# Router ranking phase: new order of token-group pairs, one more group moved to the sign path, comparison buffers re-homed, slot arithmetic shortened

A Trainium2 kernel in raw Bass, reviewed for correctness before it was run.

## The reference

~~~python
import numpy as np
import jax
import jax.numpy as jnp
def _softmax(x, axis=-1):
    return jax.nn.softmax(x, axis=axis)
def _gelu(x):
    return jax.nn.gelu(x, approximate=True)
def _silu(x):
    return jax.nn.silu(x)
def _sigmoid(x):
    return jax.nn.sigmoid(x)
def _layernorm(x, axis=-1, eps=1e-05):
    m = jnp.mean(x, axis=axis, keepdims=True)
    v = jnp.var(x, axis=axis, keepdims=True)
    return (x - m) / jnp.sqrt(v + eps)
def _scatter_add(tgt, idx, src, axis=0):
    return tgt.at[idx].add(src)
def _segment_sum(src, seg, n):
    return jax.ops.segment_sum(src, seg, n)
kernel_name = 'mk_vit_tower_d1_tok_img768_r4_cad461'
def setup_inputs(seed: int=0):
    np.random.seed(seed)
    _w = jnp.asarray
    def _rec_inputs():
        import jax
        import jax.numpy as jnp
        _rk = jax.random.key(seed)
        x = -0.00016672 + 0.999947 * jax.random.normal(jax.random.fold_in(_rk, 1), (64, 3, 96, 96), jnp.float32)
        return x
    x = _rec_inputs()
    def _L0_tok_setup():
        import jax, jax.numpy as jnp
        import numpy as np
        B, C, H, W = (64, 3, 96, 96)
        P = 16
        NH, NW = (H // P, W // P)
        N = NH * NW
        PATCH_DIM = C * P * P
        DIM = 192
        def _layernorm(x, g, b, eps=1e-05):
            mu = jnp.mean(x, axis=-1, keepdims=True)
            var = jnp.var(x, axis=-1, keepdims=True)
            return (x - mu) * jax.lax.rsqrt(var + eps) * g + b
        key = jax.random.key(seed)
        ks = jax.random.split(key, 8)
        img = jax.random.normal(ks[0], (B, C, H, W), dtype=jnp.float32)
        ln1_g = jnp.ones((PATCH_DIM,), jnp.float32)
        ln1_b = jnp.zeros((PATCH_DIM,), jnp.float32)
        W_lin = jax.random.normal(ks[1], (PATCH_DIM, DIM), jnp.float32) / np.sqrt(PATCH_DIM)
        b_lin = jnp.zeros((DIM,), jnp.float32)
        ln2_g = jnp.ones((DIM,), jnp.float32)
        ln2_b = jnp.zeros((DIM,), jnp.float32)
        pos_embedding = jax.random.normal(ks[2], (1, N + 1, DIM), jnp.float32)
        cls_token = jax.random.normal(ks[3], (1, 1, DIM), jnp.float32)
        return {'img': img, 'ln1_g': ln1_g, 'ln1_b': ln1_b, 'W_lin': W_lin, 'b_lin': b_lin, 'ln2_g': ln2_g, 'ln2_b': ln2_b, 'pos_embedding': pos_embedding, 'cls_token': cls_token}
    _L0_tok_all = _L0_tok_setup()
    _L0_tok_in = {k: v for k, v in _L0_tok_all.items() if k in ('ln1_g', 'ln1_b', 'W_lin', 'b_lin', 'ln2_g', 'ln2_b', 'pos_embedding', 'cls_token')}
    del _L0_tok_all
    def _L0_attn_setup():
        import jax, jax.numpy as jnp
        import numpy as np
        B, T, D = (2, 512, 192)
        H, K, V = (8, 64, 96)
        F = 32
        def positional_features(positions, feature_size, seq_length):
            nb = feature_size // 2
            pow_rate = np.exp(np.log(seq_length + 1) / nb).astype(np.float32)
            center_widths = pow_rate ** jnp.arange(1, nb + 1, dtype=jnp.float32) - 1.0
            emb = (center_widths[None, :] > jnp.abs(positions)[:, None]).astype(jnp.float32)
            return jnp.concatenate([emb, jnp.sign(positions)[:, None] * emb], axis=-1)
        def relative_shift(x):
            b, h, t1, t2 = x.shape
            x = jnp.pad(x, ((0, 0), (0, 0), (0, 0), (1, 0)))
            x = x.reshape(b, h, t2 + 1, t1)[:, :, 1:, :].reshape(b, h, t1, t2)
            return x[..., :(t2 + 1) // 2]
        key = jax.random.key(seed)
        ks = jax.random.split(key, 9)
        w = lambda k, shape: jax.random.normal(k, shape, jnp.float32) * 0.02
        return {'x': jax.random.normal(ks[0], (B, T, D), jnp.float32), 'Wq': w(ks[1], (D, H * K)), 'Wk': w(ks[2], (D, H * K)), 'Wv': w(ks[3], (D, H * V)), 'Wrk': w(ks[4], (F, H * K)), 'r_w_bias': w(ks[5], (H, K)), 'r_r_bias': w(ks[6], (H, K)), 'Wo': w(ks[7], (H * V, D)), 'bo': jnp.zeros((D,), jnp.float32)}
    _L0_attn_all = _L0_attn_setup()
    _L0_attn_in = {k: v for k, v in _L0_attn_all.items() if k in ('Wq', 'Wk', 'Wv', 'Wrk', 'r_w_bias', 'r_r_bias', 'Wo', 'bo')}
    del _L0_attn_all
    def _L0_ffn_setup():
        import jax, jax.numpy as jnp
        import numpy as np
        DIM = 192
        NUM_EXPERTS = 8
        TOP_K = 2
        MLP_RATIO = 4
        CAPACITY_RATIO = 1.25
        key = jax.random.key(seed)
        ks = jax.random.split(key, 6)
        B, N, C = (16, 256, DIM)
        H = MLP_RATIO * C
        s_in = 1.0 / np.sqrt(C)
        s_h = 1.0 / np.sqrt(H)
        return {'x': jax.random.normal(ks[0], (B, N, C), dtype=jnp.float32), 'Wg': jax.random.normal(ks[1], (C, NUM_EXPERTS), dtype=jnp.float32) * s_in, 'W1': jax.random.normal(ks[2], (NUM_EXPERTS, C, H), dtype=jnp.float32) * s_in, 'b1': jnp.zeros((NUM_EXPERTS, H), dtype=jnp.float32), 'W2': jax.random.normal(ks[3], (NUM_EXPERTS, H, C), dtype=jnp.float32) * s_h, 'b2': jnp.zeros((NUM_EXPERTS, C), dtype=jnp.float32)}
    _L0_ffn_all = _L0_ffn_setup()
    _L0_ffn_in = {k: v for k, v in _L0_ffn_all.items() if k in ('Wg', 'W1', 'b1', 'W2', 'b2')}
    del _L0_ffn_all
    return {'x': x, 'L0_tok_ln1_g': _L0_tok_in['ln1_g'], 'L0_tok_ln1_b': _L0_tok_in['ln1_b'], 'L0_tok_W_lin': _L0_tok_in['W_lin'], 'L0_tok_b_lin': _L0_tok_in['b_lin'], 'L0_tok_ln2_g': _L0_tok_in['ln2_g'], 'L0_tok_ln2_b': _L0_tok_in['ln2_b'], 'L0_tok_pos_embedding': _L0_tok_in['pos_embedding'], 'L0_tok_cls_token': _L0_tok_in['cls_token'], 'L0_attn_Wq': _L0_attn_in['Wq'], 'L0_attn_Wk': _L0_attn_in['Wk'], 'L0_attn_Wv': _L0_attn_in['Wv'], 'L0_attn_Wrk': _L0_attn_in['Wrk'], 'L0_attn_r_w_bias': _L0_attn_in['r_w_bias'], 'L0_attn_r_r_bias': _L0_attn_in['r_r_bias'], 'L0_attn_Wo': _L0_attn_in['Wo'], 'L0_attn_bo': _L0_attn_in['bo'], 'L0_ffn_Wg': _L0_ffn_in['Wg'], 'L0_ffn_W1': _L0_ffn_in['W1'], 'L0_ffn_b1': _L0_ffn_in['b1'], 'L0_ffn_W2': _L0_ffn_in['W2'], 'L0_ffn_b2': _L0_ffn_in['b2']}
def reference(x, L0_tok_ln1_g, L0_tok_ln1_b, L0_tok_W_lin, L0_tok_b_lin, L0_tok_ln2_g, L0_tok_ln2_b, L0_tok_pos_embedding, L0_tok_cls_token, L0_attn_Wq, L0_attn_Wk, L0_attn_Wv, L0_attn_Wrk, L0_attn_r_w_bias, L0_attn_r_r_bias, L0_attn_Wo, L0_attn_bo, L0_ffn_Wg, L0_ffn_W1, L0_ffn_b1, L0_ffn_W2, L0_ffn_b2):
    import jax
    import jax.numpy as jnp
    def _L0_tok_ref(img, ln1_g, ln1_b, W_lin, b_lin, ln2_g, ln2_b, pos_embedding, cls_token):
        import jax, jax.numpy as jnp
        import numpy as np
        B, C, H, W = (64, 3, 96, 96)
        P = 16
        NH, NW = (H // P, W // P)
        N = NH * NW
        PATCH_DIM = C * P * P
        DIM = 192
        def _layernorm(x, g, b, eps=1e-05):
            mu = jnp.mean(x, axis=-1, keepdims=True)
            var = jnp.var(x, axis=-1, keepdims=True)
            return (x - mu) * jax.lax.rsqrt(var + eps) * g + b
        b = img.shape[0]
        x = img.reshape(b, C, NH, P, NW, P)
        x = jnp.transpose(x, (0, 2, 4, 3, 5, 1))
        x = x.reshape(b, N, PATCH_DIM)
        x = _layernorm(x, ln1_g, ln1_b)
        x = jnp.einsum('bnp,pd->bnd', x, W_lin) + b_lin
        x = _layernorm(x, ln2_g, ln2_b)
        cls = jnp.broadcast_to(cls_token, (b, 1, DIM))
        x = jnp.concatenate([cls, x], axis=1)
        x = x + pos_embedding[:, :N + 1]
        return x
    def _L0_attn_ref(x, Wq, Wk, Wv, Wrk, r_w_bias, r_r_bias, Wo, bo):
        import jax, jax.numpy as jnp
        import numpy as np
        B, T, D = (2, 512, 192)
        H, K, V = (8, 64, 96)
        F = 32
        def positional_features(positions, feature_size, seq_length):
            nb = feature_size // 2
            pow_rate = np.exp(np.log(seq_length + 1) / nb).astype(np.float32)
            center_widths = pow_rate ** jnp.arange(1, nb + 1, dtype=jnp.float32) - 1.0
            emb = (center_widths[None, :] > jnp.abs(positions)[:, None]).astype(jnp.float32)
            return jnp.concatenate([emb, jnp.sign(positions)[:, None] * emb], axis=-1)
        def relative_shift(x):
            b, h, t1, t2 = x.shape
            x = jnp.pad(x, ((0, 0), (0, 0), (0, 0), (1, 0)))
            x = x.reshape(b, h, t2 + 1, t1)[:, :, 1:, :].reshape(b, h, t1, t2)
            return x[..., :(t2 + 1) // 2]
        b, t, _ = x.shape
        q = (x @ Wq).reshape(b, t, H, K).transpose(0, 2, 1, 3) * K ** (-0.5)
        k = (x @ Wk).reshape(b, t, H, K).transpose(0, 2, 1, 3)
        v = (x @ Wv).reshape(b, t, H, V).transpose(0, 2, 1, 3)
        content = jnp.einsum('bhtk,bhsk->bhts', q + r_w_bias[None, :, None, :], k)
        positions = jnp.arange(-t + 1, t, dtype=jnp.float32)
        pos_emb = positional_features(positions, F, t)
        r_k = (pos_emb @ Wrk).reshape(2 * t - 1, H, K)
        rel = jnp.einsum('bhtk,rhk->bhtr', q + r_r_bias[None, :, None, :], r_k)
        rel = relative_shift(rel)
        attn = jax.nn.softmax(content + rel, axis=-1)
        out = jnp.einsum('bhts,bhsv->bhtv', attn, v)
        out = out.transpose(0, 2, 1, 3).reshape(b, t, H * V)
        return out @ Wo + bo
    def _L0_ffn_ref(x, Wg, W1, b1, W2, b2):
        import jax, jax.numpy as jnp
        import numpy as np
        DIM = 192
        NUM_EXPERTS = 8
        TOP_K = 2
        MLP_RATIO = 4
        CAPACITY_RATIO = 1.25
        B, N, C = x.shape
        E = W1.shape[0]
        K = TOP_K
        T = B * N
        cap = int(CAPACITY_RATIO * T * K / E)
        xf = x.reshape(T, C)
        logits = xf @ Wg
        topv, topi = jax.lax.top_k(logits, K)
        w = jax.nn.softmax(topv, axis=-1)
        priority = w[:, 0]
        order = jnp.argsort(-priority)
        e_ids = topi[order].reshape(T * K)
        w_ord = w[order].reshape(T * K)
        tok_rep = jnp.repeat(order, K)
        oh = jax.nn.one_hot(e_ids, E, dtype=jnp.int32)
        pos = (jnp.cumsum(oh, axis=0) * oh).sum(-1) - 1
        keep = pos < cap
        slot = jnp.where(keep, e_ids * cap + pos, E * cap)
        buf = jnp.zeros((E * cap + 1, C), xf.dtype).at[slot].set(xf[tok_rep])
        buf_e = buf[:E * cap].reshape(E, cap, C)
        h = jax.nn.gelu(jnp.einsum('ecd,edh->ech', buf_e, W1) + b1[:, None, :], approximate=False)
        out = jnp.einsum('ech,ehd->ecd', h, W2) + b2[:, None, :]
        out_flat = jnp.concatenate([out.reshape(E * cap, C), jnp.zeros((1, C), xf.dtype)], axis=0)
        y_assign = out_flat[slot] * (w_ord * keep.astype(xf.dtype))[:, None]
        y = jnp.zeros((T, C), xf.dtype).at[tok_rep].add(y_assign)
        return y.reshape(B, N, C)
    h = _L0_tok_ref(x, L0_tok_ln1_g, L0_tok_ln1_b, L0_tok_W_lin, L0_tok_b_lin, L0_tok_ln2_g, L0_tok_ln2_b, L0_tok_pos_embedding, L0_tok_cls_token)
    h = h + _L0_attn_ref(_layernorm(h, axis=-1), L0_attn_Wq, L0_attn_Wk, L0_attn_Wv, L0_attn_Wrk, L0_attn_r_w_bias, L0_attn_r_r_bias, L0_attn_Wo, L0_attn_bo)
    h = h + _L0_ffn_ref(_layernorm(h, axis=-1), L0_ffn_Wg, L0_ffn_W1, L0_ffn_b1, L0_ffn_W2, L0_ffn_b2)
    return h
_drawn_inputs = setup_inputs
def setup_inputs(seed=0):
    import zlib
    import numpy as np
    out = dict(_drawn_inputs(seed))
    spreads = {'L0_tok_ln1_g': (1.0, 0.2),
     'L0_tok_ln1_b': (0.0, 0.1),
     'L0_tok_b_lin': (0.0, 0.1),
     'L0_tok_ln2_g': (1.0, 0.2),
     'L0_tok_ln2_b': (0.0, 0.1),
     'L0_attn_bo': (0.0, 0.1),
     'L0_ffn_b1': (0.0, 0.1),
     'L0_ffn_b2': (0.0, 0.1)}
    factors = {'L0_attn_Wq': 6.086,
     'L0_attn_Wk': 4.636,
     'L0_attn_Wrk': 8.0,
     'L0_attn_r_w_bias': 7.579,
     'L0_attn_r_r_bias': 8.0}
    for name, (base, spread) in spreads.items():
        noise = np.random.default_rng([zlib.crc32(name.encode()), seed]).standard_normal(out[name].shape)
        drawn = base * np.exp(spread * noise) if base else spread * noise
        out[name] = jnp.asarray(drawn.astype(out[name].dtype))
    for name, factor in factors.items():
        out[name] = (out[name] * factor).astype(out[name].dtype)
    return out
~~~

## The kernel before

This version passed the check below.

Parts that the change does not touch are left out, as marked.

~~~python
from contextlib import ExitStack
import numpy as np
import concourse.bass as bass
from concourse import mybir
F32 = mybir.dt.float32
BF16 = mybir.dt.bfloat16
I32 = mybir.dt.int32
ALU = mybir.AluOpType
ACT = mybir.ActivationFunctionType
AX = mybir.AxisListType
B, C, IMG, PATCH = 64, 3, 96, 16
NH = IMG // PATCH
D = 192
T = NH * NH + 1
H, K, V, F = 8, 64, 96, 32
R = 2 * T - 1
E, HID = 8, 4 * D
CAP = int(1.25 * B * T * 2 / E)
EPS = 1e-5
IPG = 3
G = IPG * T
NG = -(-B // IPG)
STEPS = NG // 2
ROWS = NG * G
LAST = B * T - (NG - 1) * G
G2 = 2 * G
KD = D // 2
HB = H // 2
WIDE = 640
SKEW = WIDE - 1
REL_IMG = T * SKEW
SPLIT = 96
PD = C * PATCH * PATCH
PC = PD // 128
XF = NH * PD
ZR = 8
TAIL = 4
XW = D + TAIL
NT = -(-CAP // 128)
HALF = CAP // 2
HC = HID // 128
N_EARLY, N_CONST, N_AW = 5, 18, 10
UNITS = NH * NH // 2
N_FILL = 2 + -(-(2 * ROWS // ZR) // 128) + (2 * ROWS % ZR > 0)
RT = 7
HALF_ULP = 2.0 ** -25
BIG = 1.0e6
assert NG % 2 == 0 and 36 * WIDE + H * R <= REL_IMG
def head_at(j):
    return j % HB * 2 + j // HB
def is_step(s, n):
    return isinstance(s, int) and s == n
def tile_rows(i):
    return min(128, CAP - 128 * i)
def build(nc, x, ln1_g, ln1_b, W_lin, b_lin, ln2_g, ln2_b, pos_embedding, cls_token,
          Wq, Wk, Wv, Wrk, r_w_bias, r_r_bias, Wo, bo, Wg, W1, b1, W2, b2,
          c_ident, c_block, c_ind, c_pos, c_iota, c_upper, c_real, c_tok, c_blank, out):
    h_dram = nc.dram_tensor("h_tokens", [ROWS, D], F32).ap()
    rel_dram = nc.dram_tensor("rel_scores", [NG * IPG * REL_IMG + WIDE], F32).ap()
    xbuf = nc.dram_tensor("routed_rows", [E * CAP, XW], F32).ap()
    ybuf = nc.dram_tensor("expert_out", [2 * ROWS, D], F32).ap()
    with ExitStack() as ctx:
        def sb(name, shape, dt=F32):
            return ctx.enter_context(nc.sbuf_tensor(name, shape, dt))
        def sem(name):
            return ctx.enter_context(nc.semaphore(name))
        PS = ctx.enter_context(nc.psum_tensor("PS", [128, 8, 512], F32))
# ... lines 68 to 87 left out
        clsP = sb("clsP", [64, D])
        wq = sb("wq", [KD, 2, H * K])
        wk = sb("wk", [KD, 2, H * K])
        wv = sb("wv", [KD, 2, H * V])
        wrk = sb("wrk", [F, H * K])
        rk = sb("rk", [128, HB, R])
# ... lines 94 to 96 left out
        boB = sb("boB", [G, D])
        wg = sb("wg", [KD, 2, E])
        def carve(memory):
            at = [0]
            def piece(parts, n, dt=F32):
                words = n if dt is F32 else n // 2
                a, at[0] = at[0], at[0] + words
                assert at[0] <= memory.shape[1]
                v = memory[0:parts, a:a + words]
                return v if dt is F32 else v.bitcast(dt)
            return piece
        wide = sb("wide", [128, (NH // 2) * XF])
        xv = wide[:, :].rearrange("p (j w f) -> p j w f", j=NH // 2, w=NH)
        piece = carve(wide)
        xT = piece(KD, 2 * G2).rearrange("p (k n) -> p k n", k=2)
        qw = piece(128, HB * G2).rearrange("p (m n) -> p m n", m=HB)
        qr = piece(128, HB * G2).rearrange("p (m n) -> p m n", m=HB)
        kT = piece(128, HB * G2).rearrange("p (m n) -> p m n", m=HB)
        v_sb = piece(G, 2 * H * V).rearrange("p (g n) -> p g n", g=2)
        rel = piece(G, 2 * H * R).rearrange("p (g n) -> p g n", g=2)
        relw = piece(G, 2 * H * T).rearrange("p (g n) -> p g n", g=2)
        sc = piece(G, 2 * H * T).rearrange("p (g n) -> p g n", g=2)
        pb = piece(G, 2 * H * G).rearrange("p (g n) -> p g n", g=2)
        pT = piece(G, 2 * H * G).rearrange("p (g n) -> p g n", g=2)
        o_sb = piece(G, 2 * H * V).rearrange("p (g n) -> p g n", g=2)
        oT = piece(128, 2 * HC * G).rearrange("p (g n) -> p g n", g=2)
        piece = carve(wide)
        hT = [piece(128, HC * CAP).rearrange("p (c n) -> p c n", c=HC) for _ in range(2)]
        piece = carve(wide)
        prow = piece(G, ROWS)
        before = piece(G, 2 * ROWS, BF16).rearrange("p (a i n) -> p a i n", a=2, i=NG)
        sgn = piece(G, RT * ROWS, BF16).rearrange("p (j i n) -> p j i n", j=RT, i=NG)
        piece = carve(wide)
        ycat = piece(G, 8 * D).rearrange("p (a b c d) -> p a b c d", a=2, b=2, c=2)
        res = piece(G, 4 * D).rearrange("p (a c d) -> p a c d", a=2, c=2)
        narrow = sb("narrow", [128, 60 * D])
        piece = carve(narrow)
        W_raw = piece(128, PC * D).rearrange("p (c d) -> p c d", c=PC)
        W_cen = piece(128, PC * D).rearrange("p (c d) -> p c d", c=PC)
        posB = piece(128, NH * NH // 2 * D).rearrange("p (j n) -> p j n", j=NH // 2)
        xTt = piece(128, 2 * 6 * 128).rearrange("p (a c n) -> p a c n", a=2, c=6)
        zt = piece(128, UNITS * D).rearrange("p (j w d) -> p j w d", j=NH // 2, w=NH)
        piece = carve(narrow)
        xe = piece(128, 2 * NT * XW).rearrange("p (a n w) -> p a n w", a=2, n=NT)
        xeT = piece(KD, 2 * CAP).rearrange("p (k n) -> p k n", k=2)
        w1s = piece(KD, 4 * HID).rearrange("p (a k n) -> p a k n", a=2, k=2)
        w2s = piece(128, 2 * HC * D).rearrange("p (a c d) -> p a c d", a=2, c=HC)
        ye_memory = piece(128, 2 * NT * D)
        ye = ye_memory.rearrange("p (a n d) -> p a n d", a=2, n=NT)
        piece = carve(ye_memory)
        own = piece(G, ROWS, BF16).rearrange("p (j n) -> p j n", j=NG)
        bn1 = sb("bn1", [128, NH // 2, NH, 2, 6])
        mv1 = sb("mv1", [128, NH // 2, NH, 2])
        ve1 = sb("ve1", [128, NH // 2, NH])
        rs1 = sb("rs1", [128, NH // 2, NH])
        bnt = sb("bnt", [128, NH // 2, NH, 6])
        mvt = sb("mvt", [128, NH // 2, NH, 2])
        vet = sb("vet", [128, NH // 2, NH])
        rst = sb("rst", [128, NH // 2, NH])
        nhalf = sb("nhalf", [128, NH])
        h_all = sb("h_all", [G, NG + 2, D])
        xr_all = sb("xr_all", [G, NG, XW])
        xn = sb("xn", [G, 2, D])
        xn2 = sb("xn2", [G, 2, D])
        xnT = sb("xnT", [KD, 2, G2])
        st = sb("st", [G, 6])
        mv = sb("mv", [G, 2, 2])
        ve = sb("ve", [G, 2])
        rs = sb("rs", [G, 2])
        st2 = sb("st2", [G, 6])
        mv2 = sb("mv2", [G, 2, 2])
        ve2 = sb("ve2", [G, 2])
# ... lines 169 to 180 left out
        l2 = sb("l2", [G, NG, E])
        ex = sb("ex", [G, NG])
        w01 = sb("w01", [G, 2, NG])
        prio = sb("prio", [G, NG])
        prio_up = sb("prio_up", [G, NG])
        prio_dn = sb("prio_dn", [G, NG])
        nudged = sb("nudged", [G, NG, G])
        lower_by = sb("lower_by", [G, G])
        ohh = sb("ohh", [G, NG, E], BF16)
        ohn = sb("ohn", [G, NG, E], BF16)
        ohs = sb("ohs", [G, E])
        ohsb = sb("ohsb", [G, E], BF16)
        onesb = sb("onesb", [G, G], BF16)
        base = sb("base", [G, 2, NG])
        tmp4 = sb("tmp4", [G, 2, 2, E])
        posk = sb("posk", [G, 2, NG])
        keep = sb("keep", [G, 2, NG])
        slot = sb("slot", [G, 2, NG])
        sloti = sb("sloti", [G, 2, NG], I32)
        b1s = sb("b1s", [128, 2, HC])
        b2s = sb("b2s", [128, 2, D])
        wb2 = sb("wb2", [128, 2, NT, D])
        first = sb("first", [128, 2, NT])
        wsel = sb("wsel", [128, 2, NT])
        wtmp = sb("wtmp", [128, 2, NT])
        dst = sb("dst", [128, 2, NT])
        dsti = sb("dsti", [128, 2, NT], I32)
        s_const = sem("const_loaded")
        s_early = sem("tok_weights_loaded")
        s_x = [[sem(f"x_loaded{j}_{f}") for f in range(2)] for j in range(NH // 2)]
        s_aw = sem("attn_weights_loaded")
        s_set = sem("memsets_done")
        s_setv = sem("dve_consts_done")
        s_gw = sem("gw_done")
        s_mean = sem("colmean_psum")
        s_rkp = sem("rk_psum")
        s_wc = sem("w_centred")
        s_rk = sem("rk_ready")
        s_xrc = [sem(f"routed_rows_copied{g}") for g in range(2)]
        s_cls = sem("cls_ready")
        s_tT = sem("tok_transposed")
        s_tTa = sem("tok_evac_act")
        s_tz = sem("tok_product")
# ... lines 224 to 305 left out
        def _(sp):
# ... lines 307 to 349 left out
            sp.dma_start(xbuf[0:n0].rearrange("(p n) w -> p n w", p=128),
                         bc(blank[:, :].rearrange("p (a w) -> p a w", a=1), [128, n0 // 128, XW])).then_inc(s_fill, 16)
            sp.dma_start(xbuf[n0:E * CAP], blank[0:E * CAP - n0, :]).then_inc(s_fill, 16)
            nz = 2 * ROWS // ZR
            for a in range(0, nz, 128):
# ... lines 355 to 357 left out
            if 2 * ROWS % ZR:
                sp.dma_start(ybuf[nz * ZR:2 * ROWS], zeros[0:2 * ROWS % ZR, 0:D]).then_inc(s_fill, 16)
            hv = h_dram[0:B * T, :].rearrange("(b t) d -> b t d", t=T)
            for j in range(NH // 2):
# ... lines 362 to 366 left out
                if j == 0:
                    sp.wait_ge(s_cls, 1)
                    sp.dma_start(hv[:, 0, :], clsP[:, :]).then_inc(s_ho[0], 16)
                    sp.dma_start(h_dram[B * T:ROWS, :], zeros[0:ROWS - B * T, 0:D]).then_inc(s_ho[0], 16)
            for j in range(NH // 2):
                sp.wait_ge(s_ho[j], 64 if j == 0 else 32)
            hg = h_dram.rearrange("(g p) d -> p g d", p=G)
            for a, b_ in ((0, 2), (2, NG)):
                sp.dma_start(h_all[0:SPLIT, a:b_], hg[0:SPLIT, a:b_]).then_inc(s_h, 16)
                sp.dma_start(h_all[SPLIT:G, a:b_], hg[SPLIT:G, a:b_]).then_inc(s_h, 16)
                sp.wait_ge(s_h, 32 if a == 0 else 64)
            def rows_of(start, n, pitch):
                return rel_dram[bass.ds(start, n * pitch)].rearrange("(p w) -> p w", w=pitch)[:, 0:H * R]
# ... lines 380 to 404 left out
            def load_rows(e, p):
# ... lines 406 to 409 left out
                sp.dma_start(xe[0:CAP - full * 128, p, full],
                             xbuf[bass.ds(e * CAP + full * 128, CAP - full * 128)]).then_inc(s_ex[p], 16)
            for p in range(2):
                load_weights(p, p)
# ... lines 414 to 417 left out
            with sp.Fori(1, E // 2) as i:
                for p in range(2):
                    e = i * 2 + p
                    sp.wait_ge(s_ye, NT * (e - 1))
                    load_weights(e, p)
                    load_rows(e, p)
            yv = ybuf.rearrange("(k g p) d -> p k g d", k=2, p=G)
            for p in range(2):
                sp.wait_ge(s_ys[p], 16 * NT * (E // 2))
            def load_y(s, p):
                for k in range(2):
# ... lines 429 to 453 left out
        def _(pe):
# ... lines 455 to 565 left out
            def scores(s, first):
                for g in range(2):
# ... lines 568 to 573 left out
                    else:
                        if g == 0:
                            pe.wait_ge(s_re[1], 1)
                        else:
                            pe.wait_ge(s_k, 2)
                    for n in range(2):
# ... lines 580 to 596 left out
            def gate_rows(s, n):
                pe.wait_ge(s_v[1], n)
                for g in range(2):
                    pe.wait_ge(s_xr[g], s + 1)
                    for k in range(2):
                        last = pe.transpose(PS[0:KD, 2, k * G2 + g * G:k * G2 + (g + 1) * G],
                                            xn2[:, g, k * KD:(k + 1) * KD], ident[0:G, 0:G])
                last.then_inc(s_xrp, 1)
            def gate(s):
                pe.wait_ge(s_xrT, s + 1)
                for g in range(2):
                    for k in range(2):
                        last = pe.matmul(PS[0:G, 3, g * E:(g + 1) * E], xnT[:, k, g * G:(g + 1) * G], wg[:, k, :],
                                         start=(g == 0 and k == 0), stop=(k == 1), skip_group_check=True)
                last.then_inc(s_lp, 1)
            def fronts(s):
                return STEPS if isinstance(s, int) and s == STEPS - 1 else s + 2
            rows_transposed(0, True)
            front(0, True)
            scores(0, True)
            rows_transposed(1, False)
            def step(s):
                front(s, False)
                back(s - 1)
                scores(s, False)
                gate_rows(s - 1, s + 1)
                rows_transposed(s + 1, False)
                gate(s - 1)
            step(1)
            with pe.Fori(2, STEPS) as s:
                step(s)
            back(STEPS - 1)
            gate_rows(STEPS - 1, STEPS)
            gate(STEPS - 1)
            pe.wait_ge(s_prio, 1)
            for g in range(NG):
                last = pe.transpose(PS[0:G, g // 4, (g % 4) * G:(g % 4 + 1) * G],
                                    bc(prio[:, g:g + 1], [G, G]), ident[0:G, 0:G])
                if g % 4 == 3 or g == NG - 1:
                    last.then_inc(s_pbp, 1)
            for j in range(NG):
                at = PS[0:G, 6 + j // 2 % 2, j % 2 * E:(j % 2 + 1) * E]
                if j < NG - RT:
                    pe.wait_ge(s_bef, j + 1)
                if j == 0:
                    pe.wait_ge(s_own, 1)
                if j % 2 == 0 and j >= 4:
                    pe.wait_ge(s_slot, j // 2 - 1)
                if j == NG - RT:
                    pe.wait_ge(s_sgn, 1)
                for i in range(NG):
                    if i == j or j < NG - RT:
                        lhsT = own[:, j, :] if i == j else before[:, j % 2, i, :]
                        last = pe.matmul(at, lhsT, ohb[:, i, :],
                                         start=(j % 2 == 0 and i == 0), stop=True, skip_group_check=True)
                    else:
                        last = pe.matmul(at, sgn[:, j - (NG - RT), i, :], ohh[:, i, :],
                                         start=(j % 2 == 0 and i == 0), stop=True, skip_group_check=True)
                if j >= NG - RT:
                    pe.matmul(at, onesb[:, :], ohsb[:, :], start=False, stop=True, skip_group_check=True)
                    last = pe.matmul(at, onesb[:, :], ohn[:, j, :], start=False, stop=True, skip_group_check=True)
                last.then_inc(s_cnt, 1)
            def expert(i2, p, first):
                e = i2 * 2 + p
                pe.wait_ge(s_ex[p], i2 * 32 + 32)
                for k in range(2):
                    for i in range(NT):
                        n = tile_rows(i)
                        last = pe.transpose(PS[0:KD, 2 * k + i // 4, 128 * (i % 4):128 * (i % 4) + n],
                                            xe[0:n, p, i, k * KD:(k + 1) * KD], ident[0:n, 0:n])
                last.then_inc(s_xep, 1)
                pe.wait_ge(s_ew[p], i2 * 64 + 64)
                pe.wait_ge(s_xea, e + 1)
                pe.wait_ge(s_xed, e + 1)
                per = 2 * HC
                for c in range(HC):
                    for n in range(2):
                        u = 2 * c + n
                        bank = 4 + u % 4
                        if u >= 4:
                            pe.wait_ge(s_hg, e * per + u - 3)
                        elif u < 2 and not first:
                            pe.wait_ge(s_ye, e * NT - 1 + u)
                        for k in range(2):
                            last = pe.matmul(PS[:, bank, 0:HALF], w1s[:, p, k, c * 128:(c + 1) * 128],
                                             xeT[:, k, n * HALF:(n + 1) * HALF], start=(k == 0), stop=(k == 1))
                        last.then_inc(s_hp, 1)
                for i in range(NT):
                    bank = 4 + i % 4
                    n = tile_rows(i)
                    if i >= 4:
                        pe.wait_ge(s_ye, e * NT + i - 3)
                    else:
                        pe.wait_ge(s_hg, e * per + per)
                    for c in range(HC):
# ... lines 692 to 700 left out
        def _(act):
# ... lines 702 to 707 left out
            def rows_transposed(s):
                act.wait_ge(s_xTp, s + 1)
                nc.scalar.copy(xT[:, :, :].rearrange("p k n -> p (k n)"), PS[0:KD, 0, 0:2 * G2]).then_inc(s_xT, 1)
            def front(s, first):
                for m2 in range(2):
# ... lines 713 to 741 left out
            def gate(s):
                act.wait_ge(s_xrp, s + 1)
                nc.scalar.copy(xnT[:, :, :].rearrange("p k n -> p (k n)"), PS[0:KD, 2, 0:2 * G2]).then_inc(s_xrT, 1)
            act.wait_ge(s_aw, 16 * N_AW)
            rows_transposed(0)
# ... lines 747 to 764 left out
            for b_ in range(3, -(-NG // 4)):
                act.wait_ge(s_pbp, b_ + 1)
                n = min(4, NG - 4 * b_) * G
                last = nc.scalar.copy(prow[:, b_ * 4 * G:b_ * 4 * G + n], PS[0:G, b_, 0:n])
# ... lines 769 to 794 left out
        def _(dve):
# ... lines 796 to 814 left out
            def ln1_end(j):
# ... lines 816 to 818 left out
                ch(last)
                v.tensor_scalar(ve1[:, j, :], mv1[:, j, :, 1], EPS, None, ALU.add).then_inc(s_v1, 1)
            for w in range(NH // 2):
                ln1_stats(0, w)
# ... lines 823 to 830 left out
            def ln2_stats(j):
# ... lines 832 to 837 left out
                ch(last)
                v.tensor_scalar(vet[:, j, :], mvt[:, j, :, 1], EPS, None, ALU.add).then_inc(s_v2, 1)
            def ln2_rows(j):
                dve.wait_ge(s_r2, j + 1)
# ... lines 842 to 845 left out
            for j in range(NH // 2):
                dve.wait_ge(s_r1, j + 1)
                for w in range(NH):
                    u = j * NH + w
                    dve.wait_ge(s_tz, u + 1)
                    v.scalar_tensor_tensor(zt[:, j, w, :], PS[:, 4 + u % 4, 0:D], rs1[:, j, w:w + 1], cB[:, :],
                                           ALU.mult, ALU.add).then_inc(s_tze, 1)
                    if j + 1 < NH // 2:
                        ln1_stats(j + 1, w)
# ... lines 855 to 863 left out
            def ln1(s):
                for g in range(2):
                    ch(v.bn_stats(st[:, :], h_all[:, 2 * s + g, :]))
                    ch(v.bn_aggr(mv[:, g, :], st[:, :]))
                v.tensor_scalar(ve[:, :], mv[:, :, 1], EPS, None, ALU.add).then_inc(s_va, 1)
                dve.wait_ge(s_ra, s + 1)
                for g in range(2):
# ... lines 871 to 894 left out
            def back(s):
# ... lines 896 to 900 left out
                for g in range(2):
                    dve.wait_ge(s_ptp[g], s + 1)
                    v.tensor_tensor(pT[:, g, :].rearrange("p (h t) -> p h t", h=H), heads(2 + 2 * g, G),
                                    bc(block[:, :].rearrange("p (a t) -> p a t", a=1), [G, H, G]),
                                    ALU.mult).then_inc(s_pt[g], 1)
                for g in range(2):
                    dve.wait_ge(s_op[g], s + 1)
                    v.tensor_tensor(o_sb[:, g, :].rearrange("p (h t) -> p h t", h=H), heads((6, 2)[g], V),
                                    bc(rinv[:, g, :].rearrange("p (h a) -> p h a", a=1), [G, H, V]),
                                    ALU.mult).then_inc(s_o[g], 1)
                dve.wait_ge(s_hb, s + 1)
                for g in range(2):
                    dve.wait_ge(s_wop[g], s + 1)
                    v.tensor_tensor(h_all[:, 2 * s + g, :], h_all[:, 2 * s + g, :], PS[0:G, g, 0:D],
                                    ALU.add).then_inc(s_h1[g], 1)
                    dve.drain()
                    ch(v.bn_stats(st2[:, :], h_all[:, 2 * s + g, :]))
                    ch(v.bn_aggr(mv2[:, g, :], st2[:, :]))
                    v.tensor_scalar(ve2[:, g:g + 1], mv2[:, g, 1:2], EPS, None, ALU.add).then_inc(s_vb[g], 1)
                for g in range(2):
                    dve.wait_ge(s_rb[g], s + 1)
# ... lines 922 to 925 left out
                    v.tensor_scalar(xn2[:, g, :], h_all[:, 2 * s + g, :], mv2[:, g, 0:1], rs2[:, g:g + 1],
                                    ALU.subtract, ALU.mult).then_inc(s_xr[g], 1)
            def logits(s):
                dve.wait_ge(s_lp, s + 1)
# ... lines 930 to 953 left out
            src = logit[:, :, :]
            for k, (m, ii) in enumerate(((m1, i1), (m2, i2))):
                ch(v.tensor_reduce(m[:, :], src, AX.X, ALU.max))
                ch(v.tensor_tensor(tmp8[:, :, :], src, col(m[:, :]), ALU.is_equal))
                ch(v.scalar_tensor_tensor(tmp8[:, :, :], tmp8[:, :, :], -8.0, io8, ALU.mult, ALU.add))
                ch(v.tensor_reduce(ii[:, :], tmp8[:, :, :], AX.X, ALU.min))
                ch(v.tensor_tensor(oh[:, k], io, col(ii[:, :]), ALU.is_equal))
                if k == 0:
                    ch(v.scalar_tensor_tensor(l2[:, :, :], oh[:, 0], -1.0e30, src, ALU.mult, ALU.add))
                    src = l2[:, :, :]
            v.tensor_tensor(ex[:, :], m2[:, :], m1[:, :], ALU.subtract).then_inc(s_d, 1)
            for k in range(2):
                ch(v.tensor_tensor(oh[:, k], oh[:, k], col(real[:, :]), ALU.mult))
            ch(v.tensor_tensor(ohb[:, :, :], oh[:, 0], oh[:, 1], ALU.add))
            dve.wait_ge(s_e, 1)
            ch(v.tensor_scalar(w01[:, 0, :], ex[:, :], 1.0, None, ALU.add))
            ch(v.reciprocal(w01[:, 0, :], w01[:, 0, :]))
            ch(v.tensor_tensor(w01[:, 1, :], w01[:, 0, :], ex[:, :], ALU.mult))
            v.tensor_scalar(prio[:, :], w01[:, 0, :], -0.75, -0.25, ALU.add, ALU.max).then_inc(s_prio, 1)
            dve.wait_ge(s_prio, 1)
            v.tensor_scalar(prio_up[:, :], prio[:, :], HALF_ULP, None, ALU.add)
            v.tensor_scalar(prio_dn[:, :], prio[:, :], -HALF_ULP, None, ALU.add).then_inc(s_nudge, 1)
            v.tensor_copy(xr_all[:, :, D], w01[:, 0, :])
            v.tensor_copy(xr_all[:, :, D + 1], w01[:, 1, :])
            v.tensor_copy(xr_all[:, :, D + 2], i1[:, :])
            v.tensor_copy(xr_all[:, :, D + 3], tok[:, :])
            for k, ii in enumerate((i1, i2)):
                v.tensor_scalar(base[:, k, :], ii[:, :], float(CAP), BIG, ALU.mult, ALU.add)
            v.tensor_scalar(lower_by[:, :], upper[:, :], HALF_ULP, None, ALU.mult)
            v.tensor_scalar(ohh[:, :, :], ohb[:, :, :], 0.5, None, ALU.mult)
            v.tensor_scalar(ohn[:, :, :], ohb[:, :, :], -0.5, None, ALU.mult)
            ch(v.tensor_reduce(ohs[:, :], ohb[:, :, :].rearrange("p g e -> p e g"), AX.X, ALU.add))
            v.tensor_scalar(ohsb[:, :], ohs[:, :], 0.5, None, ALU.mult)
            for b_ in range(3):
                dve.wait_ge(s_pbp, b_ + 1)
                last = v.tensor_copy(prow[:, b_ * 4 * G:(b_ + 1) * 4 * G], PS[0:G, b_, 0:4 * G])
            last.then_inc(s_pb, 1)
            dve.wait_ge(s_pb, 1)
            def compare(j):
                pj = prow[:, j * G:(j + 1) * G]
                if j >= 2:
                    dve.wait_ge(s_cnt, j - 1)
                for a, b_, op in ((0, j, ALU.is_le), (j + 1, NG, ALU.is_lt)):
                    if b_ > a:
                        last = v.tensor_tensor(before[:, j % 2, a:b_, :],
                                               bc(pj.rearrange("p (a n) -> p a n", a=1), [G, b_ - a, G]),
                                               bc(prio[:, a:b_].rearrange("p (i a) -> p i a", a=1),
                                                  [G, b_ - a, G]), op)
                last.then_inc(s_bef, 1)
            def compare_own():
                dve.wait_ge(s_pba, 1)
                p3 = prow[:, :].rearrange("p (j n) -> p j n", j=NG)
                l3 = bc(lower_by[:, :].rearrange("p (a n) -> p a n", a=1), [G, NG, G])
                ch(v.tensor_tensor(nudged[:, :, :], p3, l3, ALU.subtract))
                v.tensor_tensor(own[:, :, :], nudged[:, :, :], bc(prio[:, :].rearrange("p (j a) -> p j a", a=1), [G, NG, G]),
                                ALU.is_lt).then_inc(s_own, 1)
            def slots(q):
                dve.wait_ge(s_cnt, 2 * q + 2)
                w2 = slice(2 * q, 2 * q + 2)
                ranks = PS[0:G, 6 + q % 2, 0:2 * E].rearrange("p (a g e) -> p a g e", a=1, g=2)
                ch(v.tensor_tensor(tmp4[:, :, :, :], oh[:, :, w2, :], bc(ranks, [G, 2, 2, E]), ALU.mult))
                ch(v.tensor_reduce(posk[:, :, w2], tmp4[:, :, :, :], AX.X, ALU.add))
                ch(v.scalar_tensor_tensor(keep[:, :, w2], posk[:, :, w2], float(CAP),
                                          bc(real[:, w2].rearrange("p (a g) -> p a g", a=1), [G, 2, 2]),
                                          ALU.is_lt, ALU.mult))
                ch(v.tensor_tensor(slot[:, :, w2], base[:, :, w2], posk[:, :, w2], ALU.add))
                ch(v.scalar_tensor_tensor(slot[:, :, w2], keep[:, :, w2], -BIG, slot[:, :, w2], ALU.mult, ALU.add))
                v.tensor_copy(sloti[:, :, w2], slot[:, :, w2]).then_inc(s_slot, 1)
            compare(0)
            compare_own()
            for j in range(1, NG):
                if j < NG - RT:
                    compare(j)
                if j >= 2 and j % 2 == 0:
                    slots(j // 2 - 1)
            slots(NG // 2 - 1)
            def expert(e, p, i):
                dve.wait_ge(s_xep, e + 1)
                for k in range(2):
                    last = v.tensor_copy(xeT[:, k, 0:512], PS[0:KD, 2 * k, 0:512])
                last.then_inc(s_xed, 1)
                t = lambda n: xe[:, p, :, D + n]
                ch(v.tensor_scalar(first[:, p, :], t(2), eidx[:, bass.ds(e, 1)], None, ALU.is_equal))
                ch(v.tensor_tensor(wtmp[:, p, :], first[:, p, :], t(0), ALU.mult))
                ch(v.tensor_scalar(first[:, p, :], first[:, p, :], -1.0, 1.0, ALU.mult, ALU.add))
                ch(v.tensor_tensor(wsel[:, p, :], first[:, p, :], t(1), ALU.mult))
                v.tensor_tensor(wsel[:, p, :], wsel[:, p, :], wtmp[:, p, :], ALU.add).then_inc(s_wsel, 1)
                ch(v.scalar_tensor_tensor(dst[:, p, :], first[:, p, :], float(ROWS), t(3), ALU.mult, ALU.add))
                dve.wait_ge(s_ys[p], i * (16 * NT)) if not isinstance(i, int) or i else None
                v.tensor_copy(dsti[:, p, :], dst[:, p, :]).then_inc(s_di, 1)
                dve.wait_ge(s_wb, e + 1)
                for n in range(NT):
                    dve.wait_ge(s_yp, e * NT + n + 1)
                    r = tile_rows(n)
                    v.scalar_tensor_tensor(ye[0:r, p, n, :], PS[0:r, 4 + n % 4, 0:D], wsel[0:r, p, n:n + 1],
                                           wb2[0:r, p, n, :], ALU.mult, ALU.add).then_inc(s_ye, 1)
            for p in range(2):
                expert(p, p, 0)
# ... lines 1052 to 1054 left out
            def total(s, p, i):
                dve.wait_ge(s_yl[p], i * 64 + 64)
                ch(v.tensor_tensor(ycat[:, p, 0], ycat[:, p, 0], ycat[:, p, 1], ALU.add))
                if not isinstance(i, int) or i:
                    dve.wait_ge(s_out[p], i * 64)
                v.tensor_tensor(res[:, p], ycat[:, p, 0], h_all[:, bass.ds(2 * s, 2), :], ALU.add).then_inc(s_sum, 1)
            for p in range(2):
                total(p, p, 0)
# ... lines 1063 to 1067 left out
        def _(pool):
            p_ = nc.gpsimd
            def rsqrt(o, i):
                return p_.tensor_tensor(o, i, nhalf[0:i.shape[0], 0:i.shape[1]], ALU.pow)
            pool.wait_ge(s_setv, 1)
            pool.wait_ge(s_v1, 1)
            rsqrt(rs1[:, 0, :], ve1[:, 0, :]).then_inc(s_r1, 1)
            pool.wait_ge(s_const, 16 * N_CONST)
            p_.tensor_tensor(clsP[:, :], clsB[:, 0, :], clsB[:, 1, :], ALU.add).then_inc(s_cls, 1)
            rows = lambda b_: bc(b_[:, :].rearrange("p (a d) -> p a d", a=1), [128, NH, D])
            for j in range(NH // 2):
                pv = posB[:, j, :].rearrange("p (w d) -> p w d", w=NH)
                p_.tensor_tensor(pv, pv, rows(b2B), ALU.add).then_inc(s_pos, 1)
            for j in range(NH // 2):
                if j + 1 < NH // 2:
                    pool.wait_ge(s_v1, j + 2)
                    rsqrt(rs1[:, j + 1, :], ve1[:, j + 1, :]).then_inc(s_r1, 1)
                pool.wait_ge(s_v2, j + 1)
                rsqrt(rst[:, j, :], vet[:, j, :]).then_inc(s_r2, 1)
                pool.wait_ge(s_tn, j + 1)
                pool.wait_ge(s_pos, j + 1)
                p_.tensor_tensor(zt[:, j], zt[:, j], rows(g2B), ALU.mult)
                pool.drain()
                p_.tensor_tensor(zt[:, j], zt[:, j], posB[:, j, :].rearrange("p (w d) -> p w d", w=NH),
                                 ALU.add).then_inc(s_ht, 1)
            pool.wait_ge(s_aw, 16 * N_AW)
            def ln1(s):
                pool.wait_ge(s_va, s + 1)
                rsqrt(rs[:, :], ve[:, :]).then_inc(s_ra, 1)
            def bias(s):
                pool.wait_ge(s_xn, s + 1)
                hs = h_all[:, bass.ds(2 * s, 2), :]
                p_.tensor_tensor(hs, hs, bc(boB[:, :].rearrange("p (a d) -> p a d", a=1), [G, 2, D]),
                                 ALU.add).then_inc(s_hb, 1)
            def ln2(s):
                for g in range(2):
                    pool.wait_ge(s_vb[g], s + 1)
                    rsqrt(rs2[:, g:g + 1], ve2[:, g:g + 1]).then_inc(s_rb[g], 1)
                for g in range(2):
                    pool.wait_ge(s_xr[g], s + 1)
                    p_.tensor_copy(xr_all[:, 2 * s + g, 0:D], xn2[:, g, :]).then_inc(s_xrc[g], 1)
            ln1(0)
            bias(0)
            ln1(1)
            with pool.Fori(1, STEPS) as s:
                ln2(s - 1)
                bias(s)
                ln1(s + 1)
            ln2(STEPS - 1)
            for c in s_xrc:
                pool.wait_ge(c, STEPS)
            p_.memset(xe[:, :, :, :], 0.0).then_inc(s_xe0, 1)
            pool.wait_ge(s_fill, 16 * N_FILL)
            for g in range(NG):
                if g % 2 == 0:
                    pool.wait_ge(s_slot, g // 2 + 1)
                for k in range(2):
                    p_.indirect_dma_start(xbuf, bass.IndirectOffsetOnAxis(ap=sloti[:, k, g:g + 1], axis=0),
                                          xr_all[:, g, :], None, bounds_check=E * CAP - 1,
                                          oob_is_err=False).then_inc(s_sct, 16)
            def expert(e, p):
                pool.wait_ge(s_ew[p], 64 * (e // 2 + 1))
                pool.wait_ge(s_wsel, e + 1)
                if e >= 2:
                    pool.wait_ge(s_ye, NT * (e - 1))
                for n in range(NT):
                    last = p_.tensor_scalar(wb2[:, p, n, :], b2s[:, p, :], wsel[:, p, n:n + 1], None, ALU.mult)
                last.then_inc(s_wb, 1)
                pool.wait_ge(s_di, e + 1)
                for n in range(NT):
                    r = tile_rows(n)
                    pool.wait_ge(s_ye, e * NT + n + 1)
                    p_.indirect_dma_start(ybuf, bass.IndirectOffsetOnAxis(ap=dsti[0:r, p, n:n + 1], axis=0),
                                          ye[0:r, p, n, :], None, bounds_check=2 * ROWS - 1,
                                          oob_is_err=False).then_inc(s_ys[p], 16)
            for e in range(E):
                expert(e, e % 2)
_INS = ["x", "L0_tok_ln1_g", "L0_tok_ln1_b", "L0_tok_W_lin", "L0_tok_b_lin", "L0_tok_ln2_g", "L0_tok_ln2_b",
# ... lines 1146 to 1148 left out
def constants():
# ... lines 1150 to 1160 left out
    blank = np.zeros((128, XW), f)
    blank[:, XW - 1] = BIG
    return {
        "c_ident": np.eye(128, dtype=f), "c_block": block, "c_ind": ind, "c_pos": np.ascontiguousarray(pos.T),
# ... lines 1165 to 1168 left out
def kernel(**inputs):
# ... lines 1170 to 1174 left out
    for name, a in feed:
# ... lines 1176 to 1187 left out
        args.append(nc.dram_tensor(name, a.shape, mybir.dt.from_np(a.dtype), kind="ExternalInput").ap())
    args.append(nc.dram_tensor("out", (B * T, D), F32, kind="ExternalOutput").ap())
# ... lines 1190 to 1193 left out
~~~

## The change

The change shortens the phase that ranks tokens per expert. It moves one more of the 22 groups from the Vector engine's comparisons to ScalarE's sign matrices and interleaves the two kinds of pair through `RANKED`, so TensorE has sign pairs to work on while the next comparisons are prepared. The comparison masks `before` leave `wide` for memory that is idle until the experts run (`ye` and `wb2`, with `own` moving from `ye` to `xeT`), which makes room for the larger `sgn`. The slot computation drops one wait and one copy by writing int32 slots directly.

~~~diff
--- before.py
+++ after.py
@@ -41,9 +41,11 @@
 HC = HID // 128
 N_EARLY, N_CONST, N_AW = 5, 18, 10
 UNITS = NH * NH // 2
 N_FILL = 2 + -(-(2 * ROWS // ZR) // 128) + (2 * ROWS % ZR > 0)
-RT = 7
+RT = 8
+RANKED = [0, 1, 2, 7, 3, 8, 4, 9, 5, 10, 6]
+SLOTS_AFTER = {2: 0, 4: 1, 6: 2, 8: 3, 9: 4, 10: 5, 11: 6, 12: 7, 13: 8}
 HALF_ULP = 2.0 ** -25
 BIG = 1.0e6
 assert NG % 2 == 0 and 36 * WIDE + H * R <= REL_IMG
 def head_at(j):
@@ -123,9 +125,8 @@
         piece = carve(wide)
         hT = [piece(128, HC * CAP).rearrange("p (c n) -> p c n", c=HC) for _ in range(2)]
         piece = carve(wide)
         prow = piece(G, ROWS)
-        before = piece(G, 2 * ROWS, BF16).rearrange("p (a i n) -> p a i n", a=2, i=NG)
         sgn = piece(G, RT * ROWS, BF16).rearrange("p (j i n) -> p j i n", j=RT, i=NG)
         piece = carve(wide)
         ycat = piece(G, 8 * D).rearrange("p (a b c d) -> p a b c d", a=2, b=2, c=2)
         res = piece(G, 4 * D).rearrange("p (a c d) -> p a c d", a=2, c=2)
@@ -137,15 +138,18 @@
         xTt = piece(128, 2 * 6 * 128).rearrange("p (a c n) -> p a c n", a=2, c=6)
         zt = piece(128, UNITS * D).rearrange("p (j w d) -> p j w d", j=NH // 2, w=NH)
         piece = carve(narrow)
         xe = piece(128, 2 * NT * XW).rearrange("p (a n w) -> p a n w", a=2, n=NT)
-        xeT = piece(KD, 2 * CAP).rearrange("p (k n) -> p k n", k=2)
+        xeT_memory = piece(128, 2 * CAP)
+        xeT = xeT_memory[0:KD].rearrange("p (k n) -> p k n", k=2)
         w1s = piece(KD, 4 * HID).rearrange("p (a k n) -> p a k n", a=2, k=2)
         w2s = piece(128, 2 * HC * D).rearrange("p (a c d) -> p a c d", a=2, c=HC)
         ye_memory = piece(128, 2 * NT * D)
         ye = ye_memory.rearrange("p (a n d) -> p a n d", a=2, n=NT)
-        piece = carve(ye_memory)
-        own = piece(G, ROWS, BF16).rearrange("p (j n) -> p j n", j=NG)
+        wb2_memory = sb("wb2", [128, 2 * NT * D])
+        wb2 = wb2_memory[:, :].rearrange("p (a n d) -> p a n d", a=2, n=NT)
+        before = [carve(m)(G, ROWS, BF16).rearrange("p (i n) -> p i n", i=NG) for m in (ye_memory, wb2_memory)]
+        own = carve(xeT_memory)(G, ROWS, BF16).rearrange("p (j n) -> p j n", j=NG)
         bn1 = sb("bn1", [128, NH // 2, NH, 2, 6])
         mv1 = sb("mv1", [128, NH // 2, NH, 2])
         ve1 = sb("ve1", [128, NH // 2, NH])
         rs1 = sb("rs1", [128, NH // 2, NH])
@@ -198,9 +202,8 @@
         slot = sb("slot", [G, 2, NG])
         sloti = sb("sloti", [G, 2, NG], I32)
         b1s = sb("b1s", [128, 2, HC])
         b2s = sb("b2s", [128, 2, D])
-        wb2 = sb("wb2", [128, 2, NT, D])
         first = sb("first", [128, 2, NT])
         wsel = sb("wsel", [128, 2, NT])
         wtmp = sb("wtmp", [128, 2, NT])
         dst = sb("dst", [128, 2, NT])
@@ -633,21 +636,21 @@
                 last = pe.transpose(PS[0:G, g // 4, (g % 4) * G:(g % 4 + 1) * G],
                                     bc(prio[:, g:g + 1], [G, G]), ident[0:G, 0:G])
                 if g % 4 == 3 or g == NG - 1:
                     last.then_inc(s_pbp, 1)
-            for j in range(NG):
-                at = PS[0:G, 6 + j // 2 % 2, j % 2 * E:(j % 2 + 1) * E]
+            for nth, j in enumerate(2 * q + a for q in RANKED for a in range(2)):
+                at = PS[0:G, 6 + nth // 2 % 2, j % 2 * E:(j % 2 + 1) * E]
                 if j < NG - RT:
                     pe.wait_ge(s_bef, j + 1)
-                if j == 0:
+                if nth == 0:
                     pe.wait_ge(s_own, 1)
-                if j % 2 == 0 and j >= 4:
-                    pe.wait_ge(s_slot, j // 2 - 1)
+                if nth % 2 == 0 and nth >= 4:
+                    pe.wait_ge(s_slot, nth // 2 - 1)
                 if j == NG - RT:
                     pe.wait_ge(s_sgn, 1)
                 for i in range(NG):
                     if i == j or j < NG - RT:
-                        lhsT = own[:, j, :] if i == j else before[:, j % 2, i, :]
+                        lhsT = own[:, j, :] if i == j else before[j % 2][:, i, :]
                         last = pe.matmul(at, lhsT, ohb[:, i, :],
                                          start=(j % 2 == 0 and i == 0), stop=True, skip_group_check=True)
                     else:
                         last = pe.matmul(at, sgn[:, j - (NG - RT), i, :], ohh[:, i, :],
@@ -991,12 +994,12 @@
             dve.wait_ge(s_pb, 1)
             def compare(j):
                 pj = prow[:, j * G:(j + 1) * G]
                 if j >= 2:
-                    dve.wait_ge(s_cnt, j - 1)
+                    dve.wait_ge(s_cnt, 2 * RANKED.index(j // 2 - 1) + j % 2 + 1)
                 for a, b_, op in ((0, j, ALU.is_le), (j + 1, NG, ALU.is_lt)):
                     if b_ > a:
-                        last = v.tensor_tensor(before[:, j % 2, a:b_, :],
+                        last = v.tensor_tensor(before[j % 2][:, a:b_, :],
                                                bc(pj.rearrange("p (a n) -> p a n", a=1), [G, b_ - a, G]),
                                                bc(prio[:, a:b_].rearrange("p (i a) -> p i a", a=1),
                                                   [G, b_ - a, G]), op)
                 last.then_inc(s_bef, 1)
@@ -1006,28 +1009,29 @@
                 l3 = bc(lower_by[:, :].rearrange("p (a n) -> p a n", a=1), [G, NG, G])
                 ch(v.tensor_tensor(nudged[:, :, :], p3, l3, ALU.subtract))
                 v.tensor_tensor(own[:, :, :], nudged[:, :, :], bc(prio[:, :].rearrange("p (j a) -> p j a", a=1), [G, NG, G]),
                                 ALU.is_lt).then_inc(s_own, 1)
-            def slots(q):
-                dve.wait_ge(s_cnt, 2 * q + 2)
+            def slots(nth):
+                dve.wait_ge(s_cnt, 2 * nth + 2)
+                q = RANKED[nth]
                 w2 = slice(2 * q, 2 * q + 2)
-                ranks = PS[0:G, 6 + q % 2, 0:2 * E].rearrange("p (a g e) -> p a g e", a=1, g=2)
+                ranks = PS[0:G, 6 + nth % 2, 0:2 * E].rearrange("p (a g e) -> p a g e", a=1, g=2)
                 ch(v.tensor_tensor(tmp4[:, :, :, :], oh[:, :, w2, :], bc(ranks, [G, 2, 2, E]), ALU.mult))
                 ch(v.tensor_reduce(posk[:, :, w2], tmp4[:, :, :, :], AX.X, ALU.add))
-                ch(v.scalar_tensor_tensor(keep[:, :, w2], posk[:, :, w2], float(CAP),
+                v.scalar_tensor_tensor(keep[:, :, w2], posk[:, :, w2], float(CAP),
                                           bc(real[:, w2].rearrange("p (a g) -> p a g", a=1), [G, 2, 2]),
-                                          ALU.is_lt, ALU.mult))
+                                          ALU.is_lt, ALU.mult)
                 ch(v.tensor_tensor(slot[:, :, w2], base[:, :, w2], posk[:, :, w2], ALU.add))
-                ch(v.scalar_tensor_tensor(slot[:, :, w2], keep[:, :, w2], -BIG, slot[:, :, w2], ALU.mult, ALU.add))
-                v.tensor_copy(sloti[:, :, w2], slot[:, :, w2]).then_inc(s_slot, 1)
+                v.scalar_tensor_tensor(sloti[:, :, w2], keep[:, :, w2], -BIG, slot[:, :, w2], ALU.mult,
+                                       ALU.add).then_inc(s_slot, 1)
             compare(0)
             compare_own()
-            for j in range(1, NG):
-                if j < NG - RT:
-                    compare(j)
-                if j >= 2 and j % 2 == 0:
-                    slots(j // 2 - 1)
-            slots(NG // 2 - 1)
+            for j in range(1, NG - RT):
+                compare(j)
+                if j in SLOTS_AFTER:
+                    slots(SLOTS_AFTER[j])
+            for nth in range(len(SLOTS_AFTER), NG // 2):
+                slots(nth)
             def expert(e, p, i):
                 dve.wait_ge(s_xep, e + 1)
                 for k in range(2):
                     last = v.tensor_copy(xeT[:, k, 0:512], PS[0:KD, 2 * k, 0:512])
@@ -1117,11 +1121,11 @@
             for c in s_xrc:
                 pool.wait_ge(c, STEPS)
             p_.memset(xe[:, :, :, :], 0.0).then_inc(s_xe0, 1)
             pool.wait_ge(s_fill, 16 * N_FILL)
-            for g in range(NG):
-                if g % 2 == 0:
-                    pool.wait_ge(s_slot, g // 2 + 1)
+            for nth, g in enumerate(2 * q + a for q in RANKED for a in range(2)):
+                if nth % 2 == 0:
+                    pool.wait_ge(s_slot, nth // 2 + 1)
                 for k in range(2):
                     p_.indirect_dma_start(xbuf, bass.IndirectOffsetOnAxis(ap=sloti[:, k, g:g + 1], axis=0),
                                           xr_all[:, g, :], None, bounds_check=E * CAP - 1,
                                           oob_is_err=False).then_inc(s_sct, 16)
~~~

## The check

The check is the build for the chip, then a run in the instruction-level simulator with its race detector on. The run must end, and the outputs must be finite and agree with the reference within bounds. The ways it can end:

A. it passes
B. a data race: two accesses to the same memory (SBUF, PSUM or DRAM) that nothing orders, a PSUM bank conflict among them
C. a semaphore race: a wait that different increments can meet, or an increment or clear that is not ordered with a wait and can change what the wait sees
D. deadlock or hang: instructions wait on each other for ever, whether the build finds the cycle, the simulator stops, or the run times out
E. NaN or inf turns up in an output or on the way
F. wrong values: finite, but they differ from the reference by more than the check allows
G. a read of memory that was never written or still holds another tile's data, or an access out of bounds
H. the build refuses the kernel: no space, an operand or instruction that the hardware rules do not allow, or a check of the builder such as low-precision accumulation
I. the chip stops the program with an error

## The review, before the run

Sizes used: G=111, NG=22, ROWS=2442, CAP=740, NT=6, NG-RT=14. Several engine sections are left out of the text; where a conclusion relies on them, this is said.

**Ranking order and deadlock.** `RANKED` is a permutation of 0..10, so TensorE visits j = 0–5, 14, 15, 6, 7, 16, 17, 8, 9, 18, 19, 10, 11, 20, 21, 12, 13. `compare(j)` reuses the buffer of j-2 and waits for `2 * RANKED.index(j // 2 - 1) + j % 2 + 1`. For j=2..13 that is 1, 2, 3, 4, 5, 6, 9, 10, 13, 14, 17, 18, exactly the `s_cnt` value after TensorE finishes j-2.

The tight places in the interleaving:
- `compare(8)` needs cnt 9, which is j=6. That needs `s_bef` 7 and `s_slot` 3, and `compare(6)` and `slots(2)` both come earlier on DVE.
- `compare(10)` needs cnt 13, which is j=8. That needs `s_bef` 9 and `s_slot` 5, and `slots(4)` follows `compare(9)`.
- `compare(12)` needs cnt 17, which is j=10. That needs `s_bef` 11 and `s_slot` 7, and `slots(6)` follows `compare(11)`.
- j=12 needs `s_bef` 13 and `s_slot` 9. `compare(13)` and `slots(8)` need only cnt 18, which j=11 gives.

`slots(9)` and `slots(10)` then need 20 and 22. There is no cycle, and all 11 slots run once (nine in `SLOTS_AFTER`, two in the tail).

**PSUM banks 6 and 7.** Writer and reader both use the visit number: `6 + nth // 2 % 2` and `6 + nth % 2`. Visit n+2 waits for `s_slot` ≥ n+1, so `slots(n)` has read the bank. Each pair starts with an even j, whose `start` clears the bits. The odd member then overwrites its own columns first.

**Semaphores.** `s_bef`, `s_cnt` and `s_slot` each have one visible in-order producer. Pool iterates in the same order and waits `nth // 2 + 1`, so each `sloti` column exists before its scatter. The scatter count stays at 44.

**Re-homed memory.**
- `before[0]` lies in `ye_memory` (1221 of 2304 words), over old `zt`. DVE writes `ye` only after `s_yp`, after all ranking on TensorE.
- `before[1]` lies in `wb2_memory`. Pool writes `wb2` after `s_wsel`, which DVE raises after `s_xep`, which TensorE raises after its last ranking matmul.
- `own` lies in `xeT_memory` (1221 of 1480 words), words 2352–3573 of `narrow`, directly after `xe` (2352 words). Pool's memset of `xe` does not touch it. The old `posB` there was last read before `s_ht`, long before. DVE's `xeT` copy waits for `s_xep`; ScalarE's share should too, in omitted lines.
- `sgn` takes 9768 words after `prow`, 12210 of 13824. It now covers old `kT` and `v_sb`. ScalarE reaches it after `s_pbp`, which follows all attention work through `s_prio`.
- `narrow` still totals 11512 of 11520 words.

**Uninitialised reads.** `compare` skips i=j and TensorE takes `own` there. `own` is complete before the first visit.

**RT=8.** Groups 14–21 of `prow` come from banks 3–5, which ScalarE copies itself, so the sign path needs no new wait. `compare(12)` and `compare(13)` read ScalarE's part of `prow`, and follow the `s_pba` wait in `compare_own`. TensorE waits for `s_sgn` at j=14, the first sign group visited.

**Slots.** `keep` is no longer chained. The next instruction, `slot`, is chained, and DVE completes in order, so both are done before the final read. The old code relies on the same thing for `base` and for `prio_up` before `s_nudge`. The Trainium skill's VectorE page says a semaphore or one intervening DVE op removed the stale same-engine reads it measured; here `ch` is a `dve.drain()`, and the one after `slot` puts both writes before the final read.

The int32 output of `scalar_tensor_tensor` replaces a copy that did the same conversion. All values are integers below 2^24, so rounding cannot matter.

**Least trust.** The int32 output of the fused operation if the builder restricts it, and the unseen ScalarE loop that fills `sgn`, which must be written in terms of RT.

Chances: A 91%, B 3%, C 1%, D 1%, E 0.5%, F 1.5%, G 0.5%, H 1%, I 0.5%.

Forecast: A

## The result

The version passed the check.

## An earlier try

An earlier version of this change deadlocked:

~~~text
DeadlockException: Deadlock detected!
simulate(): machine quiescent with 45 timeline(s) still parked — deadlock:
  core 0 I-1682: parked on DeviceAcquire { device: Engine { engine: PE, component: WAIT_STAGE }, role: OTHER, parts: DeviceParts { mask: 65535, mode: 0 } }
  core 0 I-1682: parked on SemWait { wait: SyncWait { sync_type: semaphore, id: 205, ant_name: Some("slots_ready"), wait_mode: sem_ge_imm, wait_value: Some(7), wait_reg: None }, receive_overhead_ns: 29 }
  core 0 I-1683: parked on DeviceAcquire { device: Engine { engine: PE, component: WAIT_STAGE }, role: OTHER, parts: DeviceParts { mask: 65535, mode: 0 } }
  core 0 I-1684: parked on DeviceAcquire { device: Engine { engine: PE, component: WAIT_STAGE }, role: OTHER, parts: DeviceParts { mask: 65535, mode: 0 } }
  core 0 I-1685: parked on DeviceAcquire { device: Engine { engine: PE, component: WAIT_STAGE }, role: OTHER, parts: DeviceParts { mask: 65535, mode: 0 } }
  core 0 I-1686: parked on DeviceAcquire { device: Engine { engine: PE, component: WAIT_STAGE }, role: OTHER, parts: DeviceParts { mask: 65535, mode: 0 } }
[cut]
~~~

From that version to this one:

~~~diff
--- before.py
+++ after.py
@@ -38,19 +38,19 @@
 XW = D + TAIL
 NT = -(-CAP // 128)
 HALF = CAP // 2
 HC = HID // 128
 N_EARLY, N_CONST, N_AW = 5, 18, 10
 UNITS = NH * NH // 2
 N_FILL = 2 + -(-(2 * ROWS // ZR) // 128) + (2 * ROWS % ZR > 0)
 RT = 8
 RANKED = [0, 1, 2, 7, 3, 8, 4, 9, 5, 10, 6]
-SLOTS_AFTER = {2: 0, 4: 1, 6: 2, 8: 3, 9: 4, 11: 5, 12: 6, 13: 7}
+SLOTS_AFTER = {2: 0, 4: 1, 6: 2, 8: 3, 9: 4, 10: 5, 11: 6, 12: 7, 13: 8}
 HALF_ULP = 2.0 ** -25
 BIG = 1.0e6
 assert NG % 2 == 0 and 36 * WIDE + H * R <= REL_IMG
 def head_at(j):
     return j % HB * 2 + j // HB
 def is_step(s, n):
     return isinstance(s, int) and s == n
 def tile_rows(i):
     return min(128, CAP - 128 * i)
~~~

## Which parts matter

Each of these was run through the same check:

- the change without its part at lines 637 to 644 (from `for j in range(NG):`) of the kernel before: deadlocked ("DeadlockException: Deadlock detected! / simulate(): machine quiescent with 10 timeline(s) still parked — deadlock: /   core 0 I-1486: parked on SemWait { wait: SyncWait { sync_type: semaphore, id: 198, ant_name: Some("before_ready"), wait_mode: sem_ge_imm, wait_value: Some(9), wait_reg: None }, receive_overhead_ns: 12 }")
- the change without its part at lines 1010 to 1123 (from `def slots(q):`) of the kernel before: failed with a data race ("RaceCondition: Single-core race (core 0) / WRITE(routed_rows) without proper synchronization with prior op WRITE(routed_rows) that updates rows_scattered to 160, but this WRITE only waited on rows_scattered >= 0. Both are SDMA packets (numbered per (queue, engine) ring, over the whole run, in the order their producers registered them): prior is packet #9 on SWDGE queue 0 (qPoolDynamic) engine 12; current is packet #12 on SWDGE queue 0 (qPoolDynamic) engine 4: different SDMA engines of one queue, and nothing but a waited semaphore orders packets across en")

## Why

**Where DVE ranks between comparisons.** This is the place an earlier try got wrong. With `RANKED`, TensorE visits j = 0–5, 14, 15, 6, 7, 16, 17, 8, 9, 18, 19, 10, 11, 20, 21, 12, 13, so j=10 is visit 16 and j=12 is visit 20.

On TensorE, visit 16, after its `s_bef` wait for 11, runs `pe.wait_ge(s_slot, nth // 2 - 1)`, value 7. Only then does it issue the matmuls whose last raises `s_cnt` to 17. On DVE, `compare(12)` opens with `dve.wait_ge(s_cnt, 2 * RANKED.index(j // 2 - 1) + j % 2 + 1)`, which is 17. `slots(6)` is what raises `s_slot` to 7.

The earlier table, `11: 5, 12: 6`, put `slots(6)` behind `compare(12)`. TensorE waited for `slots(6)`, and DVE waited in front of it for visit 16. The message agrees: a PE instruction is parked on `slots_ready` with value 7. The DVE side was cut from the message and follows from the code.

The passing table, `10: 5, 11: 6`, puts `slots(6)` before `compare(12)`. It needs only count 14, which visits 0–13 give. At the other reuse points, `compare(8)` and `compare(10)` need counts 9 and 13, and every `slots` call that TensorE needs to get there stands earlier on DVE. Visits 18 and 20 need `s_slot` 8 and 9; `slots(7)` and `slots(8)` need only counts 16 and 18.

**TensorE's order and DVE's waits go together.** With the old TensorE loop header put back, j=8 is the ninth visit. It waits for `s_bef` 9 before raising `s_cnt` to 9, while `compare(8)` waits for count 9 before raising `s_bef` to 9. The run parked on `before_ready` with value 9.

**The consumers must follow the same order.** With old `slots`, the old loop that calls it and old Pool order, `slots(3)` waits for count 8 and reads bank 7. Under the new TensorE order the fourth pair there is groups 14 and 15, so groups 6 and 7 get those groups' ranks. Two tokens can then share a slot, and two scatters write one row of `xbuf`.

The detector reported two unordered writes to `routed_rows`. The earlier one brings the count to 160, the tenth scatter, which in the old order is group 4, k=1. If packets count from zero, one per scatter, #12 is the first scatter of group 6. The message does not prove that last step. In the passing version nothing orders the scatters among themselves; unique slots keep them apart, provided each rank goes to its own group through `q = RANKED[nth]` and `6 + nth % 2`.

**Space and lifetimes.** `sgn` with RT=8 needs 9768 words after 2442 of `prow`, 12210 of 13824. Keeping both masks in `wide` would add 2442 and trip the `assert` in `piece` (not run). `before[0]` and `own` together need 2442 words, more than `ye_memory`'s 2304, so `own` moved to `xeT_memory`. DVE writes `xeT` only after `s_xep`. Pool writes `wb2` after `s_wsel`, which DVE raises later than that same wait. Both come after TensorE's last ranking matmul.

**Shorter slot arithmetic.** `keep` lost its `ch`, but the next instruction, which writes `slot`, kept one, and the last instruction reads both. Dropping that second `ch` too would leave `slot` to be read with nothing between (not run).

**Not settled.** No run isolates the re-homed buffers, the unchained `keep` or the int32 output. They passed only together with the rest, and ScalarE's fill of `sgn` and the copy of `xeT` columns 512 to 739 are left out of the text.

## On a chip

The simulator pass leaves open whether a chip converts the int32 output of the fused `scalar_tensor_tensor` as the simulator does; nothing shown covers that conversion. The Trainium skill's VectorE page gives fp32 arithmetic that is exact for integers below 2^24, so the sums themselves are safe, and its remark that a semaphore or one intervening DVE op removed the stale same-engine reads it measured supports the unchained `keep`.

## The review in hindsight

The forecast was right. The deciding step was the trip-by-trip count, above all "`compare(12)` needs cnt 17, which is j=10. That needs `s_bef` 11 and `s_slot` 7, and `slots(6)` follows `compare(11)`." That is the very edge on which the earlier try deadlocked, with `slots(6)` one comparison later. The review also matched TensorE's bank formula with `slots` and with Pool's order, the pairing whose removal produced the race.

It did not say that the scatters have no order among themselves and rely on unique slots, which is why a rank mix-up shows up as a write race. That omission did not affect the verdict.

## What to carry to other kernels

When a change reorders work that several engines share, list the new visit order with its numbers. For each wait, check that the instruction raising it stands, on its own engine, before any instruction that waits for the waiter; here `slots(6)`, placed one comparison late, closed the cycle. Producer, buffer-reuse waits and consumers must take the new order together: reverting either side alone deadlocked or raced. Where scatters are kept apart only by unique indices, a wrong index can appear as a data race, so look at the index arithmetic before adding waits.
